# A change to a kernel

A Trainium2 kernel in raw Bass. Each change is traced through the code before it is run; then its result is given, and at the end why.

## The inputs

From the reference program:

~~~python
kernel_name = 'mk_gps_d1_gnn_r16_c44b5e'
~~~

The reference program's inputs, by name, type and shape:

~~~text
x: float32 [3125, 512]
src: int32 [53125]
dst: int32 [53125]
L0_gnn_Wq: float32 [2, 512, 512]
L0_gnn_bq: float32 [2, 512]
L0_gnn_Wk: float32 [2, 512, 512]
L0_gnn_Wv: float32 [2, 512, 512]
L0_gnn_Wo: float32 [2, 512, 512]
L0_gnn_bo: float32 [2, 512]
L0_gnn_W1: float32 [2, 128, 512]
L0_gnn_b1: float32 [2, 128]
L0_gnn_W2: float32 [2, 512, 128]
L0_gnn_b2: float32 [2, 512]
L0_gnn_g1: float32 [2, 512]
L0_gnn_beta1: float32 [2, 512]
L0_gnn_g2: float32 [2, 512]
L0_gnn_beta2: float32 [2, 512]
L0_gnn_ln_g: float32 [512]
L0_gnn_ln_b: float32 [512]
L0_mix_Wq: float32 [512, 512]
L0_mix_bq: float32 [512]
L0_mix_Wk: float32 [512, 512]
L0_mix_bk: float32 [512]
L0_mix_Wv: float32 [512, 512]
L0_mix_bv: float32 [512]
L0_mix_Wp: float32 [512, 512]
L0_mix_bp: float32 [512]
L0_ffn_Wg: float32 [512, 8]
L0_ffn_bg: float32 [8]
L0_ffn_W1: float32 [8, 512, 128]
L0_ffn_b1: float32 [8, 128]
L0_ffn_W2: float32 [8, 128, 512]
L0_ffn_b2: float32 [8, 512]
~~~

## The kernel

This version passes the check below. Parts that the changes do not touch are left out, as marked.

~~~python
import itertools
from contextlib import ExitStack
import concourse.bass as bass
from concourse import mybir
P = 128
N, D, H, DH = 3125, 512, 8, 64
NT = 25
ROWS = [min(P, N - P * t) for t in range(NT)]
CHUNKS = [(c, min(512, N - c)) for c in range(0, N, 512)]
NCK = len(CHUNKS)
NE = 53125
ET = 416
EP = ET * P
NCH = 8
NJ = ET // NCH
CH = NJ * P
# ... lines 17 to 24 left out
KVF = 14
# ... lines 26 to 60 left out
def build(nc, A, out):
    with ExitStack() as ctx:
        pe, dve, act, pool, sp = nc.tensor, nc.vector, nc.scalar, nc.gpsimd, nc.sync
        def sb(name, shape, dt=F32):
            return ctx.enter_context(nc.sbuf_tensor(name, shape, dt))
        def sem(name):
            return ctx.enter_context(nc.semaphore(name))
        def dram(name, shape):
            return nc.dram_tensor(name, shape, F32, kind="Internal").ap()
        with ExitStack() as under:
            xTr = under.enter_context(nc.sbuf_tensor("xTr", [P, 4, N + 1], F32R))
        xT = sb("xT", [P, 4, N + 1])
        xflat = xT[:, :, :].rearrange("p f n -> p (f n)")
        with ExitStack() as under:
            mtR = under.enter_context(nc.sbuf_tensor("mtR", [P, 3, 512], F32R))
        mt = sb("mt", [P, 2584])
        with ExitStack() as under:
            stageR = under.enter_context(nc.sbuf_tensor("stageR", [P, 4, 512], F32R))
        stage = sb("stage", [P, 4, 512])
        with ExitStack() as under:
            workR = under.enter_context(nc.sbuf_tensor("workR", [P, 3, 512], F32R))
        work = sb("work", [P, 3, 512])
        rowsb = sb("rowsb", [P, 4, 512])
        with ExitStack() as under:
            combR = under.enter_context(nc.sbuf_tensor("combR", [P, 4, 104], F32R))
        with ExitStack() as under:
            combF = under.enter_context(nc.sbuf_tensor("combF", [P, 4, 104], F32))
        ordE = sb("ordE", [P, ET])
        with ExitStack() as under:
            b2cat = under.enter_context(nc.sbuf_tensor("b2cat", [P, 512], F32R))
            fx2 = under.enter_context(nc.sbuf_tensor("fx2", [P, 512], F32))
        fvE = sb("fvE", [P, ET, 2])
        srcE = sb("srcE", [P, ET], U32)
        segs = sb("segs", [P, NJ, 2], U32)
        segS = sb("segS", [P, 2], U32)
        ident = sb("ident", [P, P])
# ... lines 97 to 100 left out
        with ExitStack() as under:
            cTr = under.enter_context(nc.sbuf_tensor("cTr", [P, 512], F32R))
        with ExitStack() as under:
            cTf = under.enter_context(nc.sbuf_tensor("cTf", [P, 512], F32))
# ... lines 105 to 126 left out
        snB = mt[:, 0:ET]
        area = ctx.enter_context(ExitStack())
        def tensor(name, shape, dt=F32):
            return area.enter_context(nc.sbuf_tensor(name, shape, dt))
        with ExitStack() as under:
            under.enter_context(nc.sbuf_tensor("under_m0", [P, 3, 4, 512], F32))
            Mraw = under.enter_context(nc.sbuf_tensor("Mraw", [P, 3, 4, 512], F32))
            Mh = under.enter_context(nc.sbuf_tensor("Mh", [P, 3, 4, 512], F32R))
        with ExitStack() as under:
            under.enter_context(nc.sbuf_tensor("under_m1", [P, 3, 4, 512], F32))
            Ml = under.enter_context(nc.sbuf_tensor("Ml", [P, 3, 4, 512], F32R))
# ... lines 138 to 141 left out
        PS = [ctx.enter_context(nc.psum_tensor(f"ps{i}", [P, 512], F32)) for i in range(8)]
# ... lines 143 to 171 left out
        def const_program():
            pool.memset(ident[:, :], 0.0).then_inc(const_made, 1)
            pool.wait_ge(const_made, 1)
            pool.affine_select(out=ident[:, :], in_=ident[:, :], compare_op=ALU.not_equal, fill=1.0, base=0,
# ... lines 176 to 181 left out
        pre = mt[:, 0:2560].rearrange("p (s b e) -> p s b e", s=5, b=TB)
        def first_loads():
# ... lines 184 to 198 left out
            sp.dma_start(rowsb[:, 0, :], A["gbq"][0].partition_broadcast(P)).then_inc(row_in, 16)
# ... lines 200 to 253 left out
        def columns_pe(t):
# ... lines 255 to 258 left out
            for k in range(3):
                pe.transpose(bank[:, k * P:k * P + r], Yt0[0:r, t, k * P:(k + 1) * P], ident[0:r, 0:r])
            pe.transpose(bank[:, 3 * P:3 * P + r], Yt0[0:r, t, 3 * P:4 * P], ident[0:r, 0:r]).then_inc(xt_turned, 1)
# ... lines 262 to 264 left out
        or_rows = rowsb[0:TP, 1, :].rearrange("p (b e) -> p b e", b=TB)
# ... lines 266 to 272 left out
        def index_dve():
# ... lines 274 to 341 left out
            dve.tensor_reduce(block[:, :], ident[:, :].rearrange("p (b s) -> p b s", b=8), AXX, ALU.add
                              ).then_inc(*step_v.up())
            dve.tensor_reduce(same16[:, :], ident[:, :].rearrange("p (b s) -> p s b", b=8), AXX, ALU.add
# ... lines 345 to 365 left out
        def index_pe():
            pe.wait_ge(xt_made, NT)
            pe.wait_ge(pre_made, 1)
            pe.transpose(PS[4][0:1, 0:TP], crowd[:, 1:2], ident[0:TP, 0:TP]).then_inc(tab_turned, 1)
            for i, (table, _) in enumerate(TABLES):
# ... lines 371 to 375 left out
                for b in range(TB - 1):
                    pe.transpose(bank[:, b * TP:(b + 1) * TP], table[:, b, :], ident[0:TP, 0:TP])
                pe.transpose(bank[:, 3 * TP:4 * TP], table[:, 3, :], ident[0:TP, 0:TP]).then_inc(tab_turned, 1)
# ... lines 379 to 390 left out
        def branch_weights_sp():
# ... lines 392 to 394 left out
            for b, row in (("mbk", 2), ("mbq", 3)):
                sp.dma_start(rowsb[:, row, :], A[b].partition_broadcast(P)).then_inc(row_in, 16)
# ... lines 397 to 399 left out
        def x_away(e, l):
            e.wait_ge(xt_moved, 32 * l + 16)
        def get_x(l):
            x_away(sp, l)
# ... lines 404 to 406 left out
        def branch_bias_sp():
            sp.wait_ge(tab_turned, TURNED)
            sp.dma_start(rowsb[:, 1, :], A["mbv"].partition_broadcast(P)).then_inc(row_in, 16)
# ... lines 410 to 447 left out
        def idle(u):
# ... lines 449 to 451 left out
        def qkv_dve(l, xs, beside):
            dve.wait_ge(row_in, ROW_Q[l])
            dve.tensor_scalar(rowsb[:, 0, :], rowsb[:, 0, :], 0.125, None, ALU.mult).then_inc(*step_v.up())
# ... lines 455 to 464 left out
            for t in range(NT):
# ... lines 466 to 471 left out
                dve.scalar_tensor_tensor(out=stage[0:r, e % 4, :], in0=PS[e % 4][0:r, :], scalar=0.125,
                                         in1=rowsb[0:r, 0, :], op0=ALU.mult, op1=ALU.add).then_inc(q_out, 1)
# ... lines 474 to 498 left out
        def qkv_pe(l, xs, Wh, Wl, beside):
            pe.wait_ge(w_lo, (12, 44)[l])
            for u in range(2 * NT):
                r = ROWS[u % NT]
                pe.wait_ge(x_lo, TURN0[l] + u + 1)
                for w in ((1, 2) if u < NT else (0,)):
                    e = 2 * u + w - 1 if u < NT else NT + u
                    f = e - 4
                    if f >= 2 * NT:
                        pe.wait_ge(q_out, NT * l + f - 2 * NT + 1)
                    elif f >= 0:
                        pe.wait_ge(kv_out, 2 * NT * l + f + 1)
                    for k in range(4):
                        xh, xl = xs[:, u % 2, 0, k, 0:r], xs[:, u % 2, 1, k, 0:r]
                        pe.matmul(PS[e % 4][0:r, :], xh, Wh[:, w, k, :], start=(k == 0), stop=False)
                        pe.matmul(PS[e % 4][0:r, :], xh, Wl[:, w, k, :], start=False, stop=False)
                        mm = pe.matmul(PS[e % 4][0:r, :], xl, Wh[:, w, k, :], start=False, stop=(k == 3))
                    mm.then_inc(qkv_mm, 1)
                beside(u)
# ... lines 518 to 553 left out
        qkv_pe(0, xs0, Wh0, Wl0, head_pe)
# ... lines 555 to 559 left out
        with ExitStack() as under:
            WoL = under.enter_context(nc.sbuf_tensor("WoL", [P, 4, 512], F32R))
            WoH = under.enter_context(nc.sbuf_tensor("WoH", [P, 4, 512], F32R))
            WA2r = under.enter_context(nc.sbuf_tensor("WA2r", [P, 4, 512], F32R))
        WA = sb("WA", [P, 3, 4, 512])
        def agg_tensors(l):
            with ExitStack() as under:
                under.enter_context(nc.sbuf_tensor(f"under_agg{l}", [P, 12800], F32))
                hi = [under.enter_context(nc.sbuf_tensor(f"aggH{l}_{i}", [P, 4, 512], F32R)) for i in range(2)]
                under.enter_context(nc.sbuf_tensor(f"under_row{l}", [P, 4, 512], F32))
                lo = under.enter_context(nc.sbuf_tensor(f"aggL{l}", [P, 4, 512], F32R))
            with ExitStack() as under:
                under.enter_context(nc.sbuf_tensor(f"under_part{l}", [P, 12800], F32))
                part_lo = under.enter_context(nc.sbuf_tensor(f"partL{l}", [P, 8, 512], F32R))
                part_hi = under.enter_context(nc.sbuf_tensor(f"partH{l}", [P, 8, 512], F32R))
            return hi, [lo, stageR], part_hi, part_lo
        bgr = WA[:, 0].rearrange("p k o -> p (k o)")[:, 1200:1208]
        router = WA[:, 0].rearrange("p k o -> p (k o)")[:, 0:1200].rearrange("p (s e) -> p s e", s=6)
        aggH, aggL, partH, partL = agg_tensors(0)
        Y, G = tensor("Y1", [P, 12800]), tensor("G1", [P, 16, 512])
        def pair(G, i):
            return G[:, i:i + 2, :].rearrange("p a b -> p (a b)")
        MOVED = (0, 1, 4, 7, 2, 5, 8, 3, 6, 9)
        def last_tile(i):
            a, b = 1024 * i, 1024 * (i + 1) - 1
            return NT - 1 if a // (N + 1) != b // (N + 1) else b % (N + 1) // P
        def edge_views(Y, G, l):
            kvs = [Y[:, 1024 * i:1024 * (i + 1)] for i in range(12)]
            kT = [work[:, i, :] for i in range(3)]
            pT = [stage[:, 2, :]]
            spare = [WA[:, w, 2 * i:2 * i + 2, :].rearrange("p a b -> p (a b)") for w in range(3) for i in range(2)]
            moved = [xflat[:, 1024 * i:1024 * (i + 1)] for i in MOVED]
            if l == 0:
# ... lines 593 to 599 stand in the diff
            onehot = [Y[:, 12288 + P * i:12288 + P * (i + 1)] for i in range(2)]
            return kvs, probs, qblk, onehot, kT, pT
        def join_views(Y, G):
            part = [G[0:TP, 4 * i:4 * i + 4, :] for i in range(2)]
            wide = [Y[0:H, 1024 * i:1024 * i + SEQ + 1] for i in range(5)]
            fixm, fixl = (Y[0:H, 5120 + 1024 * i:5120 + 1024 * i + SEQ].rearrange("p (t k) -> p t k", k=2)
                          for i in range(2))
            lastm, smin_l, ssum_l = (Y[:, 7168 + ET * i:7168 + ET * (i + 1)] for i in range(3))
            return part, wide, fixm, fixl, lastm, smin_l, ssum_l
        def crowd_views(Y):
            at = [9216]
            def take(p, n):
                ap = Y[0:p, at[0]:at[0] + n]
                at[0] += n
                return ap
            wide = [take(HC, P + 1) for _ in range(2)] + [take(HC, P) for _ in range(4)]
            return wide, take(P, HC), take(P, HC), take(P, P), [
                take(HC, 2 * NJ).rearrange("p (j k) -> p j k", k=2) for _ in range(2)]
        kvs, probs, qblk, onehot, kT, pT = edge_views(Y, G, 0)
        TURN_BANKS, SC, AG = [[PS[4], PS[2], PS[3]] for l in range(2)], [PS[5], PS[6]], PS[7]
        smin = stage[:, 1, 0:ET]
        tail = [xflat[:, 10240 + 512 * i:10240 + 512 * (i + 1)] for i in range(4)]
        qslots = [stage[:, 3, :], tail[0], tail[1]]
        aggrow = [stage[:, 0, :], tail[2], tail[3]]
        hotT = [hotTs[:, i, :] for i in range(3)]
        ends = mt[0:H, 512:512 + SEQ + 2].bitcast(I32).rearrange("p (t k) -> p t k", k=2)
        snB = mt[:, 0:ET]
        kv_in = [sem(f"kv_in{i}") for i in range(KVF)]
        q_in, sct = [sem(f"q_in{i}") for i in range(NB)], [sem(f"sct{i}") for i in range(NB)]
        seg_idx = sem("seg_idx")
        hot, turned, out_a, out_d = sem("hot"), sem("turned"), sem("out_a"), sem("out_d")
# ... lines 631 to 639 left out
        def out_views(G):
            return k4(fx3[:, :]), (k4(partH[:, 2, :]), k4(partH[:, 3, :])), G[:, 15, :], mt[:, 1536:2048], rowsb[:, 0, :], WA[:, 2]
# ... lines 642 to 647 left out
        def out_sp(l, views):
            qT, oT, qb, ob, outb, Wp = views
            if l == 0:
# ... lines 651 to 654 left out
                sp.dma_start(rowsb[:, 1, :], A["mbp"].partition_broadcast(P)).then_inc(row_in, 16)
# ... lines 656 to 668 left out
        def out_pe(l, views):
            qT, oT, qb, ob, outb, Wp = views
            def features(bank, t, buf, made):
                r = ROWS[t]
                for k in range(3):
                    pe.transpose(bank[:, k * P:k * P + r], buf[0:r, k * P:(k + 1) * P], ident[0:r, 0:r])
                pe.transpose(bank[:, 3 * P:3 * P + r], buf[0:r, 3 * P:4 * P], ident[0:r, 0:r]).then_inc(made, 1)
# ... lines 676 to 712 left out
        def out_dve(l, views):
# ... lines 714 to 716 left out
            for t, k in out_steps(l):
# ... lines 718 to 743 left out
                if k == 28:
# ... lines 745 to 747 left out
                    dve.tensor_tensor(outb[0:r, :], PS[1][0:r, :], rowsb[0:r, 1, :], ALU.add).then_inc(b_read, 1)
# ... lines 749 to 774 left out
        def turn_table(l):
            order = [("hot", 0), ("hot", 1), ("q", 0)]
            order += [("k", n) for n in range(LOOK[l])]
            for g in range(NQ + AGG_AT):
                b, x = divmod(g, 2)
                order += [("k", n) for n in range(4 * g + LOOK[l], 4 * g + LOOK[l] + 4) if n < ET]
                if x == 0 and b + 2 < NJ:
                    order.append(("hot", b + 2))
                if x == 1 and b + 1 < NJ:
# ... lines 784 to 787 left out
            for e, (kind, n) in enumerate(order):
                who = "d" if kind in ("hot", "p") or kind == "k" and n % 4 == K_DVE[l] else "a"
# ... lines 790 to 796 left out
        def banks(l):
            return TURN_BANKS[l]
        def place_of(l, kind, n):
            return TURNED_AT[l][0][kind, n]
        def kv_before(l, a):
            return l * uses(ET, KVF, a)
        def filled_for(e, l, j):
            e.wait_ge(filled, (7 + min(j, 1), 9)[l])
        def is_turned(e, l, kind, n):
            e.wait_ge(turned, TURNS * l + place_of(l, kind, n) + 1)
        def is_emptied(e, l, place):
            who, count = TURNED_AT[l][1][place]
            if who == "a":
                e.wait_ge(out_a, ALL_A * l + count)
            else:
                e.wait_ge(out_d, ALL_D * l + count)
        def one_hot(l, j):
            if j >= 2:
                is_turned(dve, l, "hot", j - 2)
            dve.tensor_tensor(onehot[j % 2].rearrange("p (q x s) -> p q x s", q=4, x=2),
                              iota[:, :].unsqueeze(1).unsqueeze(1).to_broadcast([P, 4, 2, CAP]),
                              ordb[:, j, :, :].unsqueeze(3).to_broadcast([P, 4, 2, CAP]), ALU.is_equal
                              ).then_inc(hot, 1)
        def empty_hot(l, j):
            is_turned(dve, l, "hot", j)
            bank = banks(l)[place_of(l, "hot", j) % len(banks(l))]
            if j >= 3:
                dve.wait_ge(sc, ET * l + NCH * (j - 2))
            if l == 0:
                dve.tensor_tensor(seg_t[:, :, :], bank[:, P:P + 16].rearrange("p (c k) -> p k c", k=2),
                                  blockc[:, :, :].rearrange("p x q -> p (x q)").unsqueeze(1).to_broadcast([P, 2, 8]),
                                  ALU.mult).then_inc(*step_v.up())
            dve.tensor_copy(hotT[j % 3], bank[:, 0:P]).then_inc(out_d, 1)
            if l == 0:
                dve.wait_ge(*step_v.now())
                dve.tensor_reduce(seg_f[:, :], seg_t[:, :, :], AXX, ALU.add).then_inc(*step_v.up())
# ... lines 833 to 843 stand in the diff
            last.then_inc(filled, 1)
        kb = [mt[:, 512 * i:512 * (i + 1)] for i in range(2)]
        vb = [h8(mt[:, 1024 + 520 * i:1024 + 520 * (i + 1)]) for i in range(2)]
        BD = k4(mt[:, 2064:2584])
        qs = [rowsb[:, 0, :], work[:, 0, :]]
        mixq = dram("mixq", [N, D])
        m_p, m_r = sem("m_p"), sem("m_r")
        m_neg, m_exp, m_soft, m_ctx, m_bd = sem("m_neg"), sem("m_exp"), sem("m_soft"), sem("m_ctx"), sem("m_bd")
        mq_st = [sem(f"mq_st{i}") for i in range(2)]
        EARLY = NT - 6
        def branch_sp():
            for t in range(NT):
                sp.wait_ge(m_soft, 2 * t + 2)
                sp.dma_start(mixq[P * t:P * t + ROWS[t], :], qs[t % 2][0:ROWS[t], :]).then_inc(mq_st[t % 2], 16)
        def branch_pe():
            def context(t):
                r, u = ROWS[t], t % 2
                pe.wait_ge(m_soft, 2 * t + 1)
                pe.wait_ge(m_r, 3 * t + 2)
                for h in range(H):
                    a, c = 64 * (h % 2), 65 * (h // 2)
                    mm = pe.matmul(PS[6][a:a + 64, c:c + 65], kb[u][0:r, DH * h:DH * (h + 1)], vb[u][0:r, h, :],
                                   start=(t == 0 and h < 2), stop=(t == NT - 1 and h >= 6), skip_group_check=True)
                mm.then_inc(m_ctx, 1)
            pe.wait_ge(w_lo, 24)
            for t in range(NT):
                r = ROWS[t]
                pe.wait_ge(x_lo, 2 * NT + t + 1)
                for w in range(3):
# ... lines 873 to 886 left out
                if t == EARLY + 1:
                    pe.wait_ge(tab_made, TAB)
                    pe.wait_ge(hot, 1)
                    pe.transpose(TURN_BANKS[0][0][:, 0:P], onehot[0], ident[:, :])
                    pe.matmul(TURN_BANKS[0][0][:, P:P + 16], onehot[0],
                              fvE[:, 0:NCH, :].rearrange("p c k -> p (c k)"), start=True, stop=True, skip_group_check=True
                              ).then_inc(turned, 1)
# ... lines 894 to 916 left out
        def branch_dve():
# ... lines 918 to 925 left out
            def key(t):
# ... lines 927 to 931 left out
                dve.tensor_tensor(b, bank[0:r, :], rowsb[0:r, 2, :], ALU.add).then_inc(m_r, 1)
# ... lines 933 to 943 left out
            def value(t):
                r = ROWS[t]
                bank = bank_of(3 * t + 1)
                dve.tensor_tensor(vb[t % 2][0:r, :, 0:DH], h8(bank[0:r, :]), h8(rowsb[0:r, 1, :]), ALU.add
                                  ).then_inc(m_r, 1)
            def query(t):
# ... lines 950 to 954 left out
                dve.tensor_tensor(q, bank[0:r, :], rowsb[0:r, 3, :], ALU.add).then_inc(m_r, 1)
# ... lines 956 to 975 left out
            for t in range(NT):
# ... lines 977 to 986 left out
                if t == EARLY:
                    dve.wait_ge(tab_made, TAB)
                    one_hot(0, 0)
                    tables_stored(dve, 0)
                    clear_slots(0)
                if t == EARLY + 2:
                    empty_hot(0, 0)
# ... lines 994 to 1013 left out
        start_row = G[0:1, 11, 0:ET]
        def start_turn_pe():
            for b in range(TB):
                last = pe.transpose(PS[0][0:1, b * TP:(b + 1) * TP], start[:, b:b + 1], ident[0:TP, 0:TP])
# ... lines 1018 to 1021 left out
        def start_spread_pe():
            pe.wait_ge(*next_of(jd_seen))
            pe.matmul(PS[1][0:TP, 0:ET], ident[0:1, 0:1].to_broadcast([1, TP]), start_row, start=True, stop=True
# ... lines 1025 to 1027 left out
            dve.tensor_copy(snB[0:TP, :], PS[1][0:TP, 0:ET]).then_inc(*jd_made.up())
        def attend_pool(l, begin):
            KV = KVN[l]
            kv_stored(pool, l)
            if l == 0:
                pool.wait_ge(qkv_mm, QKV_E)
            else:
                pool.wait_ge(w2_mm, WO)
            def fetch(n):
                a = n % KV
                if n >= KV:
                    pool.wait_ge(agg, NQ * l + (n - KV) // 4 + 1)
                if n >= KVF:
                    is_turned(pool, l, "k", n - KVF)
                pool.indirect_dma_start(out=kvs[a], out_offset=None, in_=KVd[l][:, :],
                                        in_offset=bass.IndirectOffsetOnAxis(ap=srcE[:, n:n + 1], axis=0)
                                        ).then_inc(kv_in[n % KVF], 16)
            def fetch_slots(j):
                if l == 0:
                    pool.wait_ge(seg_idx, j + 1)
                if j >= NB:
                    is_turned(pool, l, "q", j - NB)
                pool.indirect_dma_start(out=qslots[j % NB], out_offset=None, in_=Qd[l][:, :],
                                        in_offset=bass.IndirectOffsetOnAxis(ap=segs[:, j, 1:2], axis=0),
                                        bounds_check=N - 1, oob_is_err=False).then_inc(q_in[j % NB], 16)
            def scatter(j):
                if l == 0 and j == 0:
                    pool.wait_ge(zeroed, ZEROED)
                pool.wait_ge(ev, NJ * l + j + 1)
                pool.indirect_dma_start(out=aggd[l][:, :],
# ... lines 1058 to 1071 stand in the diff
                begin(pool)
            filled_for(pool, l, 0)
            fetch_slots(0)
            for n in range(KVF - 3, KVF):
                fetch_moved(n)
            if l == 0:
                begin(pool)
            filled_for(pool, l, 1)
            fetch_slots(1)
            ahead = 2 + l
            if l == 1:
                fetch_slots(2)
            at = KVF
            for g in range(NQ + AGG_AT + 2):
                while at < ET and at < KVF + LOOK[l] + 4 * (g + 1):
                    fetch(at)
                    at += 1
                j = g // 2 + ahead
                if g % 2 == 0 and j < NJ:
                    fetch_slots(j)
                x = (g - 2 - AGG_AT) // 2
                if g % 2 == AGG_AT % 2 and 0 <= x < NJ:
                    scatter(x)
        def attend_pe(l, side):
            pe.wait_ge(q_out, NT * (l + 1))
            pe.wait_ge(kv_out, 2 * NT * (l + 1))
            if l == 0:
                pe.wait_ge(tab_made, TAB)
            def bank_of(kind, n):
                e = place_of(l, kind, n)
# ... lines 1102 to 1104 left out
            def turn_hot(j):
                pe.wait_ge(hot, NJ * l + j + 1)
                bank = bank_of("hot", j)
                mm = pe.transpose(bank[:, 0:P], onehot[j % 2], ident[:, :])
                if l == 0:
                    mm = pe.matmul(bank[:, P:P + 16], onehot[j % 2],
                                   fvE[:, NCH * j:NCH * (j + 1), :].rearrange("p c k -> p (c k)"), start=True, stop=True,
                                   skip_group_check=True)
                mm.then_inc(turned, 1)
            def turn_q(j):
                pe.wait_ge(q_in[j % NB], 16 * (uses(NJ, NB, j % NB) * l + j // NB + 1))
                bank = bank_of("q", j)
                for k in range(4):
                    mm = pe.transpose(bank[:, k * P:(k + 1) * P], qslots[j % NB][:, k * P:(k + 1) * P], ident[:, :])
                mm.then_inc(turned, 1)
            def turn_k(n):
                a = n % KVN[l]
                bank = bank_of("k", n)
                pe.wait_ge(kv_in[n % KVF], 16 * (kv_before(l, n % KVF) + n // KVF + 1))
                for k in range(4):
                    mm = pe.transpose(bank[:, k * P:(k + 1) * P], kvs[a][:, k * P:(k + 1) * P], ident[:, :])
                mm.then_inc(turned, 1)
            def turn_p(g):
                pe.wait_ge(normed, NQ * l + g + 1)
                bank = bank_of("p", g)
                for i in range(4):
                    mm = pe.transpose(bank[:, i * P:(i + 1) * P], pT[g % len(pT)][:, i * P:(i + 1) * P], ident[:, :])
                mm.then_inc(turned, 1)
            def masks(g):
# ... lines 1134 to 1137 left out
                if g % 2 == 0:
                    is_emptied(pe, l, place_of(l, "hot", j))
                for i in range(4):
                    pe.matmul(bank[:, P * i:P * (i + 1)], maskA[:, 4 * (g % 2) + i, :], hotT[j % 3], start=(i == 0),
                              stop=False, skip_group_check=True)
            def score(n):
                g, i = divmod(n, 4)
                j, c = divmod(n, NCH)
                bank = SC[g % 2]
                at = slice(P * i, P * (i + 1))
                if c == 0:
                    is_emptied(pe, l, place_of(l, "q", j))
                is_emptied(pe, l, place_of(l, "k", n))
                for k in range(4):
                    mm = pe.matmul(bank[32 * k:32 * k + 32, at], qblk[j % 2][:, k, 2 * (c % 4) + c // 4, :],
                                   kT[n % len(kT)][:, k * P:(k + 1) * P], start=False, stop=True, skip_group_check=True)
                mm.then_inc(sc, 1)
            def gather(g, part):
                x = g % 2
                if part == 0:
                    is_emptied(pe, l, place_of(l, "p", g))
                    if x == 0 and g:
                        pe.wait_ge(ev, NJ * l + g // 2)
                for h in range(4 * part, 4 * part + 4):
                    for i in range(4):
                        a = (4 * g + i) % KVN[l]
                        mm = pe.matmul(AG[32 * i:32 * i + 32, DH * h:DH * (h + 1)], probs[x][:, i, h, :],
                                       kvs[a][:, D + DH * h:D + DH * (h + 1)], start=(x == 0 and h == 0), stop=(x == 1),
                                       skip_group_check=True)
                if part:
                    mm.then_inc(agg, 1)
# ... lines 1169 to 1176 stand in the diff
                turn_k(n)
            if l == 0:
                pe.wait_ge(m_bd, 1)
                start_spread_pe()
            for g in range(NQ + AGG_AT):
                b, x = divmod(g, 2)
                next(side, None)
                for i in range(4):
                    if 4 * g + LOOK[l] + i < ET:
                        turn_k(4 * g + LOOK[l] + i)
                    if i == 1:
                        if g > AGG_AT:
                            gather(g - 1 - AGG_AT, 1)
                        next(side, None)
                if x == 0 and b + 2 < NJ:
                    turn_hot(b + 2)
                if x == 1 and b + 1 < NJ:
                    turn_q(b + 1)
                if g >= AGG_AT:
                    turn_p(g - AGG_AT)
                next(side, None)
                if g < NQ:
                    masks(g)
                    for i in range(4):
                        score(4 * g + i)
                if g >= AGG_AT:
                    gather(g - AGG_AT, 0)
                next(side, None)
            gather(NQ - 1, 1)
        def attend_dve(l, side, begin, work_free):
# ... lines 1207 to 1211 left out
            def empty_p(g):
# ... lines 1213 to 1215 left out
                    dve.wait_ge(agg, NQ * l + g - 1)
                dve.tensor_copy(probs[x][:, :, :, CAP * x:CAP * (x + 1)],
                                bank[:, :].rearrange("p (c h s) -> p c h s", c=4, h=H)).then_inc(out_d, 1)
            def least(g):
                dve.wait_ge(sc, ET * l + 4 * (g + 1))
                dve.tensor_reduce(smin[:, 4 * g:4 * g + 4], SC[g % 2][:, :].rearrange("p (c e) -> p c e", c=4), AXX, ALU.min
                                  ).then_inc(mins, 1)
            def empty_k(n):
                bank = bank_of("k", n)
                if n >= len(kT):
                    dve.wait_ge(sc, ET * l + n + 1 - len(kT))
                dve.tensor_copy(kT[n % len(kT)], bank[:, :]).then_inc(out_d, 1)
            def normalise(g):
                dve.wait_ge(exps, NQ * l + g + 1)
                dve.reciprocal(rec4[:, :], ssum[:, 4 * g:4 * g + 4]).then_inc(*step_v.up())
                done()
                p4 = pT[g % len(pT)].rearrange("p (c e) -> p c e", c=4)
                dve.tensor_tensor(p4, p4, rec4[:, :].unsqueeze(2).to_broadcast([P, 4, P]), ALU.mult).then_inc(normed, 1)
            def empty_agg(j):
                dve.wait_ge(agg, NQ * l + 2 * j + 2)
                if j >= NB or l:
                    dve.wait_ge(sct[j % NB], 16 * (uses(NJ, NB, j % NB) * l + j // NB))
                dve.tensor_copy(aggrow[j % NB], AG[:, :]).then_inc(ev, 1)
            begin(dve)
            tables_stored(dve, l)
            work_free(dve)
            if l == 0:
                x_away(dve, l)
                dve.memset(qslots[1], 0.0)
# ... lines 1245 to 1258 stand in the diff
                    empty_k(n)
            if l == 0:
                starts_dve()
            for g in range(NQ + AGG_AT):
                b, x = divmod(g, 2)
                next(side, None)
                if 4 * g + LOOK[l] + 1 < ET:
                    empty_k(4 * g + LOOK[l] + 1)
                if g > AGG_AT and (g - 1 - AGG_AT) % 2:
                    empty_agg((g - 1 - AGG_AT) // 2)
                next(side, None)
                if x == 0 and b + 2 < NJ:
                    empty_hot(l, b + 2)
                if g >= AGG_AT:
                    empty_p(g - AGG_AT)
                next(side, None)
                if g < NQ:
                    least(g)
                if 0 <= g - 1 < NQ:
                    normalise(g - 1)
                if x == 1 and b + 3 < NJ:
                    one_hot(l, b + 3)
                next(side, None)
            empty_agg(NJ - 1)
        def attend_act(l, side, begin, work_free):
            tables_stored(act, l)
            begin(act)
            work_free(act)
            def empty_k(n):
                is_turned(act, l, "k", n)
                if n >= len(kT):
                    act.wait_ge(sc, ET * l + n + 1 - len(kT))
                act.activation(kT[n % len(kT)], banks(l)[place_of(l, "k", n) % len(banks(l))][:, :], ACT.Copy).then_inc(out_a, 1)
            def empty_q(j):
# ... lines 1293 to 1296 left out
                for y in range(2):
                    r = slice(64 * y, 64 * y + 64)
                    last = act.activation(qblk[j % 2][r, :, :, CAP * y:CAP * (y + 1)],
                                          bank[r, :].rearrange("p (k b s) -> p k b s", k=4, b=8), ACT.Copy, scale=-1.0)
                last.then_inc(out_a, 1)
            def exps_of(g):
                act.wait_ge(mins, NQ * l + g + 1)
                if g >= len(pT):
                    is_turned(act, l, "p", g - len(pT))
                for i in range(4):
                    t = 4 * g + i
                    last = act.activation(pT[g % len(pT)][:, P * i:P * (i + 1)], SC[g % 2][:, P * i:P * (i + 1)], ACT.Exp,
# ... lines 1309 to 1315 left out
            for g in range(NQ + AGG_AT):
# ... lines 1317 to 1323 left out
                if x == 1 and b + 1 < NJ:
# ... lines 1325 to 1329 left out
        def edges_done(e, l):
            e.wait_ge(agg, NQ * (l + 1))
            e.wait_ge(ev, NJ * (l + 1))
        def edges_stored(e, l):
            for i in range(NB):
                e.wait_ge(sct[i], 16 * uses(NJ, NB, i) * (l + 1))
# ... lines 1336 to 1346 left out
        def crowded(l):
            E, J = ET * l, NJ * l
            ckv = [Y[:, 1024 * i:1024 * (i + 1)] for i in range(9)]
            (pen, same, sA, sB, sC, nfT), scores, wts, iota_all, fixes = crowd_views(Y)
# ... lines 1351 to 1379 left out
            def crowd_sp():
                begin(sp)
                sp.wait_ge(nf_out, 16)
                for j in range(NJ):
# ... lines 1384 to 1402 left out
            def crowd_pool():
# ... lines 1404 to 1406 left out
                for j in range(NJ):
# ... lines 1408 to 1429 left out
            def crowd_dve():
# ... lines 1431 to 1435 left out
                for j in range(NJ):
# ... lines 1437 to 1471 left out
            def crowd_pe():
                begin(pe)
                for j in range(NJ):
# ... lines 1475 to 1477 left out
                    pe.transpose(PS[0][0:HC, 0:P], scores, ident[:, :]).then_inc(x_pe, 1)
                    pe.wait_ge(*exped(j))
                    pe.transpose(PS[0][:, 0:HC], sA, ident[0:HC, 0:HC]).then_inc(x_pe, 1)
# ... lines 1481 to 1489 left out
            def crowd_act():
                begin(act)
                for j in range(NJ):
# ... lines 1493 to 1537 left out
        def stats_pe(l):
# ... lines 1539 to 1541 left out
            pe.matmul(PS[0][:, 0:ET], ident[:, P - 1:P].to_broadcast([P, P]), ordE[:, :], start=True, stop=True
                      ).then_inc(*jp_made.up())
            pe.matmul(PS[2][0:H, 0:ET], ident[:, 0:P:CAP], smin, start=True, stop=True)
            pe.matmul(PS[3][0:H, 0:ET], ident[:, 0:P:CAP], ssum[:, :], start=True, stop=True).then_inc(*jp_made.up())
# ... lines 1546 to 1571 left out
        def join_dve(l):
# ... lines 1573 to 1586 left out
            alone = Y[0:H, 9216:9216 + ET]
# ... lines 1588 to 1636 left out
        def join_pe(l):
            for kind in range(2):
                pe.wait_ge(*next_of(jd_seen))
                src = wide[kind][:, 0:SEQ].rearrange("p (t k) -> p t k", k=2)
                for i in range(8):
                    k, b = divmod(i, TB)
                    mm = pe.transpose(PS[4][0:TP, 64 * kind + i * H:64 * kind + i * H + H],
                                      src[:, b * TP:(b + 1) * TP, k], ident[0:H, 0:H])
# ... lines 1645 to 1700 left out
        def finish_sp(l, meanwhile):
            sp.wait_ge(join_mm, 8 * (l + 1))
            sp.wait_ge(run_out, 16 * TB * (l + 1))
            for t in range(NT):
# ... lines 1705 to 1708 left out
                sp.dma_start(G[0:ROWS[t], 8 + t % 4, :], aggd[l][P * t:P * t + ROWS[t], :]).then_inc(slot_in[t % 4], 16)
# ... lines 1710 to 1712 left out
        def finish_pe(l):
            pe.wait_ge(wa_in, WA_IN[l])
            pe.wait_ge(w_lo, WO_CUT[l] + 4)
            def turn_row(t):
                r, bank, row = ROWS[t], PS[4 + t % 2], G[:, 8 + t % 4, :]
# ... lines 1718 to 1720 left out
                for f in range(3):
                    pe.transpose(bank[:, f * P:f * P + r], row[0:r, f * P:(f + 1) * P], ident[0:r, 0:r])
                pe.transpose(bank[:, 3 * P:3 * P + r], row[0:r, 3 * P:4 * P], ident[0:r, 0:r]).then_inc(ag_tr, 1)
# ... lines 1724 to 1881 left out
        any_ = crowd_flag()
        views = out_views(G)
        sides = out_sp(0, views), out_pe(0, views), out_dve(0, views), out_act(0, views)
        for side in sides:
            next(side)
        attend_pool(0, begin0)
        attend_pe(0, sides[1])
        attend_dve(0, sides[2], begin0, work_free0)
        attend_act(0, sides[3], begin0, work_free0)
        for side in sides:
            for _ in side:
                pass
        part, wide, fixm, fixl, lastm, smin_l, ssum_l = join_views(Y, G)
        ends_sp(0)
        out_done(sp, 0)
        layer_weights(0)
        stats_pe(0)
        stats_dve(0)
        stats_act(0)
        crowded(0)
        join_sp(0)
        get_x(0)
        sp.wait_ge(m_st, 16 * len(OUT_TILES[0]))
        sp.dma_start(rowsb[:, 0, :], A["gbq"][1].partition_broadcast(P)).then_inc(row_in, 16)
        join_dve(0)
        join_pe(0)
        join_act(0)
        join_pool(0)
        area.close()
        with ExitStack() as under:
            under.enter_context(nc.sbuf_tensor("under_wl", [P, 3, 4, 512], F32))
            Wl1 = under.enter_context(nc.sbuf_tensor("Wl", [P, 3, 4, 512], F32R))
        Wh1, Wraw = tensor("Wh", [P, 3, 4, 512], F32R), tensor("Wraw", [P, 3, 4, 512])
        tensor("gap", [P, 512 + 6144])
        xs1 = tensor("xs", [P, 2, 2, 4, P], F32R)
        def next_weights():
            for i, w in enumerate(("WqT", "WkT", "WvT")):
                sp.dma_start(Wraw[:, i], kpo(A[w][1])).then_inc(w_in[i], 16)
        def cut_act(n):
            if n < 12:
                act.wait_ge(w_in[n // 4], 64)
                act.activation(Wh1[:, n // 4, n % 4, :], Wraw[:, n // 4, n % 4, :], ACT.Copy).then_inc(w_hi, 1)
        def cut_dve(n):
            if n < 12:
                dve.wait_ge(w_hi, WO_CUT[0] + 4 + n + 1)
                dve.tensor_tensor(Wl1[:, n // 4, n % 4, :], Wraw[:, n // 4, n % 4, :],
                                  Wh1[:, n // 4, n % 4, :].bitcast(F32), ALU.subtract).then_inc(w_lo, 1)
        finish_sp(0, next_weights)
        finish_pe(0)
        later_act = finish_act(0, cut_act, nothing)
        later_dve = finish_dve(0, cut_dve)
        def x1_ready(t):
            if t % 4 == 0:
                next(later_act, None)
            is_normal(act, 1, t // 4)
# ... lines 1937 to 1945 stand in the diff
                put_x(1)
                sp.wait_ge(w2_mm, WO)
                out_weights()
        qkv_sp(1, x_done)
        area.close()
        aggH, aggL, partH, partL = agg_tensors(1)
        with ExitStack() as under:
            W1lo = under.enter_context(nc.sbuf_tensor("W1lo", [P, 4, 8, P], F32R))
            W1hi = under.enter_context(nc.sbuf_tensor("W1hi", [P, 4, 8, P], F32R))
            W2hi = under.enter_context(nc.sbuf_tensor("W2hi", [P, 8, 512], F32R))
            under.enter_context(nc.sbuf_tensor("under_w2", [P, 9, 512], F32))
            W2lo = under.enter_context(nc.sbuf_tensor("W2lo", [P, 8, 512], F32R))
        Y, G = tensor("Y2", [P, 12800]), tensor("G2", [P, 16, 512])
        kvs, probs, qblk, onehot, kT, pT = edge_views(Y, G, 1)
        part, wide, fixm, fixl, lastm, smin_l, ssum_l = join_views(Y, G)
        def begin1(e):
            e.wait_ge(qkv_mm, 2 * QKV_E)
        def work_free1(e):
            e.wait_ge(w2_mm, WO)
        views = out_views(G)
        sides = out_sp(1, views), out_pe(1, views), out_dve(1, views), out_act(1, views)
        for side in sides:
            next(side)
        attend_pool(1, begin1)
        attend_pe(1, sides[1])
        attend_dve(1, sides[2], begin1, work_free1)
        attend_act(1, sides[3], begin1, work_free1)
        for side in sides:
            for _ in side:
                pass
        ends_sp(1)
        out_done(sp, 1)
        layer_weights(1)
        stats_pe(1)
        stats_dve(1)
        stats_act(1)
        crowded(1)
        join_sp(1)
        get_x(1)
        join_dve(1)
        join_pe(1)
        join_act(1)
        join_pool(1)
        W1raw = Y[:, 0:4096].rearrange("p (k e f) -> p k e f", k=4, e=8)
        W2raw = G[:, 8:16, :]
        HID0, OUT0, JOIN0, CUT0, FILL0 = 2 * NCK, 2 * WO, 16, WO_CUT[1] + 4, 9
# ... lines 1992 to 2026 left out
        Yt = G[:, 0:8, :]
        wg = router[:, 0, 0:32].rearrange("p (k e) -> p k e", k=4)
        pr, ta, tb_, tc, cbin = (router[:, 1 + s, :].rearrange("p (t e) -> p t e", t=NT) for s in range(5))
        fx = [Y[:, 12288:12800], WA[:, 0, 3, :], fx2[:, :], fx3[:, :]]
        xlo = [WoH, WA2r]
        q1 = qblk1[:, :, :, :].rearrange("p k b s -> p (k b s)")
        combB = [rowsb[:, 0, :], rowsb[:, 3, :], q1[:, 0:512], q1[:, 512:1024]]
        hid = [mt[:, 1536 + 512 * i:2048 + 512 * i] for i in range(2)]
# ... lines 2035 to 2085 left out
        def front_pool(tiles):
            for t in tiles:
# ... lines 2088 to 2093 left out
                pool.tensor_tensor(stage[0:r, u, :], stage[0:r, u, :], rowsb[0:r, 2, :], ALU.add).then_inc(res_row, 1)
        def front_pe(c):
            def rows_turn(i, t):
# ... lines 2097 to 2100 left out
                for k in range(4):
                    mm = pe.transpose(turn_bank(e)[0:r, k * P:(k + 1) * P], xT[:, k, cols(t)], ident[:, :])
                mm.then_inc(mo_tr, 1)
            def columns_turn(i, t):
# ... lines 2105 to 2107 left out
                for k in range(4):
                    mm = pe.transpose(turn_bank(e)[:, k * P:k * P + r], fx[t % 4][0:r, k * P:(k + 1) * P], ident[0:r, 0:r])
                mm.then_inc(mo_tr, 1)
            first, second = halves(c)
            for s in range(STEPS):
# ... lines 2113 to 2130 left out
                if s == 23:
# ... lines 2132 to 2134 left out
                    for i, t in first + second:
                        mm = pe.transpose(turn_bank(e)[0:104, P * i:P * i + ROWS[t]], combF[0:ROWS[t], i, :],
                                          ident[0:ROWS[t], 0:ROWS[t]])
# ... lines 2138 to 2172 left out
        def front_dve(c):
# ... lines 2174 to 2189 left out
            def residual(t):
                r, u = ROWS[t], t % 2
                dve.scalar_tensor_tensor(out=fx[t % 4][0:r, :], in0=fx[t % 4][0:r, :], scalar=mv[0:r, t, 0:1],
                                         in1=rowsb[0:r, 1, :], op0=ALU.subtract, op1=ALU.mult).then_inc(*step_v.up())
# ... lines 2194 to 2303 left out
        def moe_sp():
            sp.wait_ge(run_out, 32 * TB)
            sp.dma_start(rowsb[:, 1, :], A["ln_g"].partition_broadcast(P)).then_inc(row_in, 16)
            sp.dma_start(rowsb[:, 2, :], A["ln_b"].partition_broadcast(P)).then_inc(row_in, 16)
# ... lines 2308 to 2315 left out
            for i in range(3):
                sp.dma_start(rowsb[32 * i:32 * i + 8, 0, :], A["Eb2"]).then_inc(vec_in, 16)
# ... lines 2318 to 2346 left out
        def moe_pool():
            pool.memset(rowsb[0:72, 0, :], 0.0).then_inc(filled, 1)
# ... lines 2349 to 2361 left out
            pool.tensor_tensor(b2cat[64:72, :], rowsb[64:72, 0, :], b2cat[64:72, :].bitcast(F32), ALU.subtract
# ... lines 2363 to 2408 left out
        def moe_act():
            act.wait_ge(vec_in, 96)
            act.activation(wgcat[:, :, 0:8], wg, ACT.Copy).then_inc(w_hi, 1)
            act.activation(b2cat[0:72, :], rowsb[0:72, 0, :], ACT.Copy).then_inc(w_hi, 1)
# ... lines 2413 to 2498 left out
~~~

## The check

Each version is built for the chip and then run in the instruction-level simulator with its race detector on. The run must end, and the outputs must be finite and agree with the reference within bounds. A version can fail by a data race, a semaphore race, a deadlock, NaN or inf, wrong values, a read of memory that it has not written, or a refusal by the build. The simulator fills memory that was never written with NaN and refuses most reads of bytes that still belong to an earlier tile. The race detector takes semaphore waits and drains, with what follows from them, as order. Queue order serves between TensorE's matmuls and transposes, except in the row-tile case below; on another engine it does not order a compute instruction's write after an earlier compute instruction's read, whatever the distance. It also counts as data races, when nothing orders them, two engines on one PSUM bank and 32-partition quadrant, reads included; two matmuls from different row tiles of one tiling mode into one bank and quadrant; and two Pool instructions in which different Q7 cores both read or both write the same 16 partitions, the cores being counted from each operand's start partition. A wait on an engine's compute instruction covers its earlier compute instructions. Most reads of SBUF or PSUM bytes last written under another tensor's name are refused, padding included.

## Change 1, to the kernel above

~~~diff
--- before.py
+++ after.py
@@ -593,7 +593,7 @@
                 kvs = spare[0:2] + [pair(G, i) for i in (0, 2)] + moved + kvs + [mt[:, 512:1536], pair(rowsb, 2)]
                 kT += [G[:, 12 + i, :] for i in range(3)]
             else:
-                kvs = [mt[:, 512:1536], pair(rowsb, 2)] + spare[0:2] + moved + kvs + [pair(G, i) for i in (0, 2)]
+                kvs = [mt[:, 512:1536], pair(rowsb, 2)] + spare[0:2] + [pair(G, i) for i in (0, 2)] + moved + kvs
                 kT += [G[:, 12 + i, :] for i in range(3)]
             probs = [pair(G, i).rearrange("p (c h s) -> p c h s", c=4, h=H) for i in (4, 6)]
             qblk = [pair(G, 8).rearrange("p (k b s) -> p k b s", k=4, b=8), qblk1[:, :, :, :]]
@@ -833,11 +833,8 @@
                 dve.wait_ge(*step_v.now())
                 dve.tensor_scalar(segs[:, j, :], seg_f[:, :], FAR, None, ALU.add).then_inc(seg_idx, 1)
         def clear_slots(l):
-            dve.memset(qslots[0], 0.0)
-            if l == 1:
-                x_away(dve, l)
-                for slots in qslots[1:]:
-                    dve.memset(slots, 0.0)
+            if l == 0:
+                dve.memset(qslots[0], 0.0)
             for i in range(2):
                 dve.memset(qblk[i], 0.0)
                 last = dve.memset(probs[i], 0.0)
@@ -1058,14 +1055,14 @@
                                         out_offset=bass.IndirectOffsetOnAxis(ap=segs[:, j, 0:1], axis=0),
                                         in_=aggrow[j % NB], in_offset=None, bounds_check=AGG_ROWS - 1,
                                         oob_is_err=False).then_inc(sct[j % NB], 16)
-            early = 4
+            early = (4, 6)[l]
             def fetch_moved(n):
                 pool.wait_ge(x_lo, (2, 4)[l] * NT + last_tile(MOVED[n - early]) + 1)
                 fetch(n)
             for n in range(early):
                 fetch(n)
             x_away(pool, l)
-            for n in range(early, KVF - 3):
+            for n in range(early, max(early, KVF - 3)):
                 fetch_moved(n)
             tables_stored(pool, l)
             if l == 1:
@@ -1169,8 +1166,6 @@
             if l == 0:
                 pe.wait_ge(m_r, 3 * NT)
                 start_turn_pe()
-            if l == 1:
-                turn_hot(0)
             turn_hot(1)
             turn_q(0)
             for n in range(LOOK[l]):
@@ -1245,14 +1240,9 @@
                 dve.memset(qslots[2], 0.0).then_inc(filled, 1)
                 start_row_dve()
                 dve.wait_ge(tab_made, TAB)
-            if l == 1:
-                one_hot(l, 0)
-            one_hot(l, 1)
-            if l == 1:
-                empty_hot(l, 0)
+            if l == 0:
+                one_hot(l, 1)
             empty_hot(l, 1)
-            if l == 1:
-                clear_slots(l)
             one_hot(l, 2)
             for n in range(LOOK[l]):
                 if n % 4 == K_DVE[l]:
@@ -1937,9 +1927,20 @@
         def beside_x1(u):
             if u % 4 == 0:
                 next(later_dve, None)
+            if u == NT + 2:
+                clear_slots(1)
+            if u == NT + 6:
+                one_hot(1, 0)
+                one_hot(1, 1)
+            if u == NT + 14:
+                empty_hot(1, 0)
+        def hot_x1(u):
+            if u == NT + 10:
+                pe.wait_ge(hot, NJ + 1)
+                pe.transpose(TURN_BANKS[1][0][:, 0:P], onehot[0], ident[:, :]).then_inc(turned, 1)
         qkv_dve(1, xs1, beside_x1)
         qkv_act(1, xs1, x1_ready, idle, idle)
-        qkv_pe(1, xs1, Wh1, Wl1, idle)
+        qkv_pe(1, xs1, Wh1, Wl1, hot_x1)
         def x_done(e):
             if e == 2 * NT:
                 is_normal(sp, 1, NCK - 1)
~~~

### Trace

1. The hunks in order.
- `edge_views`, l == 1: the two pairs `pair(G, 0)` and `pair(G, 2)` move from the end of `kvs` to slots 4 and 5.
- `clear_slots`: for l == 1 it no longer clears any of `qslots`. `qblk`, `probs` and the `filled` increment remain.
- `attend_pool`: `early` becomes 4 for layer 0 and 6 for layer 1, and the `fetch_moved` range gets a `max`.
- `attend_pe`: `turn_hot(0)` of layer 1 is removed.
- `attend_dve`: for layer 1, `one_hot(l, 0)`, `one_hot(l, 1)`, `empty_hot(l, 0)` and `clear_slots(l)` are removed. `empty_hot(l, 1)` and `one_hot(l, 2)` remain.
- `beside_x1`: gains `clear_slots(1)` at u = 27, `one_hot(1, 0)` and `one_hot(1, 1)` at u = 31, and `empty_hot(1, 0)` at u = 39.
- `hot_x1`: new, given to `qkv_pe(1, ...)`. At u = 35 it turns `onehot[0]` into PS[4] and increments `turned`.

2. `kvs` order and `early`. In layer 1 the list becomes mt, rowsb, two spares, two G pairs, then `moved`. Does `MOVED[n - early]` still name the slot being fetched? With early = 6, n = 6 gives `kvs[6]` = `moved[0]` = `xflat` piece 0, and `MOVED[0]` = 0. The range is 6 to 10, since KVF - 3 = 11, and the later loop takes n = 11, 12, 13, which are `MOVED[5..7]`. Layer 0 keeps 4 and range 4 to 10. The indices agree.

3. Slots 4 and 5 are now fetched before `x_away(pool, 1)`. Are those bytes free? The offsets in the area, in fp32 elements, are: Y 0 to 12800 and G 12800 to 20992. While the second projection runs, Wh is 0 to 6144, Wraw is 6144 to 12288, `gap` is 12288 to 18944 and xs is 18944 to 20992. G rows 0 to 11 therefore lie inside `gap`, and rows 0 to 3 are not used by the projection. The Pool queue also meets `pool.wait_ge(w2_mm, WO)` before it fetches. No conflict shows in the printed lines.

4. Removed clears of `qslots`. `fetch_slots` uses `bounds_check=N - 1, oob_is_err=False`, so rows with an out-of-range index keep old bytes, and `turn_q` transposes all 128 partitions. `qslots[0]` is `stage[:, 3, :]`, which `qkv_dve` writes as `stage[0:r, e % 4, :]`. Full tiles of r = 128 fill all partitions under the name `stage`, with finite q rows. The tails are `xflat`, layer 1's x. The lines that write that x, and under which of the names `xT` and `xTr`, are left out, so this point stays open. Whether old finite rows can matter in an empty slot rests on the masks, which are partly left out too.

5. Semaphores of the moved turn. `one_hot(1, 0)` raises `hot` to NJ + 1 and `one_hot(1, 1)` to NJ + 2, both on VectorE. `hot_x1` waits for NJ + 1, and `turn_hot(1)` later waits for NJ * 1 + 1 + 1 = NJ + 2. `hot_x1` makes `turned` TURNS + 1, and `is_turned(dve, 1, "hot", 0)` asks for `place_of` + 1 = 1 above TURNS, because `order` begins with ("hot", 0). These counts close. `out_d` and `filled` still get one increment each, in the same relative order on the same engine.

6. Can the early turn deadlock? TensorE at u = 35 needs VectorE's work of u = 31. VectorE at u = 39 needs TensorE's u = 35. The order moves forward: f for u = 35 is 25 + 35 - 4 = 56, so TensorE needs `q_out` of only 25 + 7 by then. VectorE's exact place of `beside` is left out, but four steps of distance on each side leave no cycle visible. PS[4] is outside the `PS[e % 4]` of the projection. The lines of the `later_dve` steps are left out, so any use of PS[4] in them stays open.

7. Which tensors do the moved calls name? `clear_slots` uses `qblk` and `probs`, `one_hot` uses `onehot`, and `empty_hot` uses `hotT`, which is persistent. These are names of `build`, looked up when the helper is called. `qkv_dve(1, xs1, beside_x1)` is called before the lines `area.close()`, `Y, G = tensor("Y2", [P, 12800]), tensor("G2", [P, 16, 512])` and `kvs, probs, qblk, onehot, kT, pT = edge_views(Y, G, 1)`. At that call the last assignment is `edge_views(Y, G, 0)`, made on "Y1" and "G1". So the memsets and the one-hot compares are recorded with Y1 and G1 as destinations.

8. Is writing through Y1 and G1 after their area closed itself refused or harmful? `finish_sp(0, ...)` already names `G[0:ROWS[t], 8 + t % 4, :]` after the second `area.close()`, so the build accepts the handle. The bytes: `onehot` is Y 12288 to 12544, inside `gap`. `probs` is G rows 4 to 7 and `qblk[0]` rows 8 and 9, also inside `gap`. No live weight or `xs1` byte is overwritten. The addresses are the ones Y2 and G2 will have, if the area reopens at the same base as its sizes suggest.

9. Do the later reads use the same name? `hot_x1` is traced within `qkv_pe(1, ...)`, still before the reassignment, so its read of `onehot[0]` is Y1 after a Y1 write, and that one closes. `turn_hot(1)` is traced in `attend_pe(1, ...)`, after the reassignment: `pe.transpose(bank[:, 0:P], onehot[j % 2], ident[:, :])` reads `onehot[1]` = Y2[:, 12416:12544]. The only write of that one-hot is the `one_hot(1, 1)` of u = 31, under Y1. `attend_dve` now runs `one_hot(l, 1)` only `if l == 0`, and its next one-hot is j = 2, which goes to `onehot[0]`. Nothing writes `onehot[1]` under Y2 before the read. The check refuses most reads of bytes last written under another tensor's name.

10. The same holds for the cleared buffers. `empty_p` writes only `CAP * x:CAP * (x + 1)` of `probs[x]`, while `gather` reads `probs[x][:, i, h, :]` whole. The other half was zeroed under G1 and is read under G2. `qblk[0]` is written by `empty_q` only in half the columns per partition half, and `score` reads all 128 partitions of its slice, so its zeros are also G1's. `qblk1` is a separate persistent tensor and is unaffected.

11. Could an ordering fault come earlier? The `onehot[1]` write is ordered with `turn_hot(1)` by `hot` at NJ + 2, so the access is ordered but carries the wrong name. The hidden PS[4] users and the names under `tail` are only possible faults, whereas the renamed read happens on every schedule.

12. Forecast: the Python names move from layer 0's views to layer 1's only after the hoisted calls are traced. The first transpose of `onehot[1]` in layer 1's attention then reads bytes of Y2 that only Y1 wrote. The run should stop there with a refused read, and `probs` and `qblk[0]` would follow if it did not.

Verdict before the run: it reads memory that it has not written, or goes out of bounds (chance of passing: 5 in 100).

### Result

The version read memory that it had not written, or went out of bounds.

~~~text
RuntimeError: Attempt to read data for sbuf tensor G2 (id: 90) accessed memory that's potentially conflicting with
  - G1 (line 130, 
~~~

## Trying a fix

Steps 7 and 10 found this fault: the hoisted `clear_slots(1)` zeroes `probs` and `qblk[0]` through G1, the name in the cut message, while layer 1 reads them as G2. Step 9's `onehot[1]` has the same slip on Y1 and Y2; the patch gives both layer 1's handles before `qkv_dve(1, ...)`.

~~~diff
--- before.py
+++ after.py
@@ -1900,4 +1900,7 @@
         area.close()
         with ExitStack() as under:
+            with ExitStack() as near:
+                Y2 = near.enter_context(nc.sbuf_tensor("Y2", [P, 12800], F32))
+                G2 = near.enter_context(nc.sbuf_tensor("G2", [P, 16, 512], F32))
             under.enter_context(nc.sbuf_tensor("under_wl", [P, 3, 4, 512], F32))
             Wl1 = under.enter_context(nc.sbuf_tensor("Wl", [P, 3, 4, 512], F32R))
@@ -1939,4 +1942,5 @@
                 pe.wait_ge(hot, NJ + 1)
                 pe.transpose(TURN_BANKS[1][0][:, 0:P], onehot[0], ident[:, :]).then_inc(turned, 1)
+        _, probs, qblk, onehot, _, _ = edge_views(Y2, G2, 1)
         qkv_dve(1, xs1, beside_x1)
         qkv_act(1, xs1, x1_ready, idle, idle)
@@ -1957,5 +1961,6 @@
             under.enter_context(nc.sbuf_tensor("under_w2", [P, 9, 512], F32))
             W2lo = under.enter_context(nc.sbuf_tensor("W2lo", [P, 8, 512], F32R))
-        Y, G = tensor("Y2", [P, 12800]), tensor("G2", [P, 16, 512])
+        tensor("held2", [P, 20992])
+        Y, G = Y2, G2
         kvs, probs, qblk, onehot, kT, pT = edge_views(Y, G, 1)
         part, wide, fixm, fixl, lastm, smin_l, ssum_l = join_views(Y, G)
~~~

Y2 and G2 now exist at the area's base before the projection, so the clears and one-hots carry the names that attention reads. `held2` keeps the same 20992 elements reserved. `Y` and `G` stay on layer 0 until `Y, G = Y2, G2`. The removed clears of `qslots` could still expose bytes under another name, and a left-out helper might use a changed view; both weigh on the chance. Chance of passing: 69 in 100.

The patched version passed the check.

The run confirms that layer 1's names, given before `qkv_dve(1, xs1, beside_x1)`, satisfy the check; the patched version was not run on a chip. By the printed offsets the instructions reach the same bytes in the same order, so the patch only quiets the check. It gives up nothing of the change. Passing the views of Y2 and G2 to `clear_slots`, `one_hot` and the transpose in `hot_x1` should serve too (not run). No hunk ran alone.

## Why change 1 failed

The deciding rule is the check's: most reads of bytes last written under another tensor's name are refused, even at the same address. Before the change, `clear_slots(l)` and both one-hots of layer 1 stood in `attend_dve`, traced after `edge_views(Y, G, 1)`, so writer and reader shared a name.

By the printed allocations both handles start at the same offset above the area base, and TensorE's waits on `hot` cover the earlier memsets. A chip would therefore find the same zeros, and only the checker objects (not run).

The trace in hindsight. The forecast was right. Step 7 decided it: the names are rebound only after the hoisted calls are recorded. Step 10 holds the buffers that the message fits.

Step 12 is false in "The run should stop there", said of `onehot[1]`. That buffer lies in Y2, and the reported read is of G2, where `probs` and `qblk[0]` lie. Why the earlier Y2 read was not the one reported is not settled by the printed lines.

Steps 4 and 6 left doubts resting on left-out lines: the uncleared `qslots` and other users of PS[4]. The patched version keeps both, so neither fails the check. Step 5 is false in "in the same relative order": `clear_slots(1)`, which raises `filled`, came after layer 1's `empty_hot` of j = 0 and 1 and now comes before both. The patched version keeps the new order, so it is not the fault.

To carry over. When a helper call that uses rebound Python names is moved earlier, check which tensor each name denotes when the call is recorded, and whether later reads use the same tensor's name.
